# A change to a kernel

A Trainium2 kernel in raw Bass. Each change is traced through the code before it is run; then its result is given, and at the end why.

## The inputs

From the reference program:

~~~python
kernel_name = 'mk_dlrm_tower_d1_rec_r8_c4f279'
~~~

The reference program's inputs, by name, type and shape:

~~~text
dense_ctx: float32 [1024, 16]
ids: int32 [1024, 26]
tbl_0: float32 [1000, 32]
tbl_1: float32 [12500, 32]
tbl_2: float32 [1250, 32]
tbl_3: float32 [1000, 32]
tbl_4: float32 [125000, 32]
tbl_5: float32 [1250, 32]
tbl_6: float32 [1000, 32]
tbl_7: float32 [1250, 32]
tbl_8: float32 [1000, 32]
tbl_9: float32 [1250, 32]
tbl_10: float32 [12500, 32]
tbl_11: float32 [1000, 32]
tbl_12: float32 [1250, 32]
tbl_13: float32 [12500, 32]
tbl_14: float32 [125000, 32]
tbl_15: float32 [12500, 32]
tbl_16: float32 [12500, 32]
tbl_17: float32 [12500, 32]
tbl_18: float32 [12500, 32]
tbl_19: float32 [1250, 32]
tbl_20: float32 [125000, 32]
tbl_21: float32 [1250, 32]
tbl_22: float32 [1000, 32]
tbl_23: float32 [12500, 32]
tbl_24: float32 [1000, 32]
tbl_25: float32 [1000, 32]
W_top1: float32 [272, 512]
b_top1: float32 [512]
W_top2: float32 [512, 256]
b_top2: float32 [256]
W_top3: float32 [256, 1]
L0_rec_W1: float32 [128, 26, 26]
L0_rec_b1: float32 [128]
L0_rec_W2: float32 [128, 128, 26]
L0_rec_b2: float32 [128]
~~~

## The kernel

This version passes the check below. Lines that stand in the diff are not repeated here, as marked.

~~~python
from contextlib import ExitStack
import concourse.bass as bass
from concourse import mybir
F32 = mybir.dt.float32
I32 = mybir.dt.int32
U32 = mybir.dt.uint32
ALU = mybir.AluOpType
ACT = mybir.ActivationFunctionType
B = 1024
F = 26
K = 32
H = 128
DC = 16
N1 = 512
N2 = 256
TILE = 128
NT = B // TILE
Q = TILE // K
# ... lines 19 to 27 stand in the diff
def first(y):
    return 0 if y < A else A
def group(y):
    return 1 if T <= y < A else 2
G1_PAIRS = sum(y + 1 for y in range(T, A))
G1_ROWS = G1_PAIRS + A
G2_PAIRS = sum(y - first(y) + 1 for y in range(F) if group(y) == 2)
G2_ROWS = G2_PAIRS + 1
ROW = [sum(v - first(v) + 1 for v in range(y) if group(v) == group(y)) for y in range(F)]
PCOLS = G1_ROWS + G2_ROWS
L2 = F + 1
L1 = F - T + 1
C1_AT = L2
CSLOTS = L2 + L1
ONES2, ONES1 = F, C1_AT + L1 - 1
CROSS = 9
CROSS_ROWS = [A * min(CROSS, NBF - c) for c in range(0, NBF, CROSS)]
S_ONES1 = L2
S_CROSS = S_ONES1 + 1
S_PACK = S_CROSS + len(CROSS_ROWS)
# ... lines 48 to 55 stand in the diff
MW = MB + 1
def at(i, j):
    return F * i + j if i < CUT else MA + (F - CUT) * (i - CUT) + (j - CUT)
def step_i(i):
    return F if i < CUT else F - CUT
def parts(lo, hi):
    return [(u, v) for u, v in ((lo, min(hi, CUT)), (max(lo, CUT), hi)) if u < v]
def tower_kernel(nc, dense, ids, tables, wt1, bt1, wt2, bt2, wt3, cw1, cb1, cw2, cb2, out):
    with ExitStack() as ctx:
        def sb(name, shape, dt=F32):
            return ctx.enter_context(nc.sbuf_tensor(name, shape, dt))
        def bank(name):
# ... lines 68 to 101 stand in the diff
        ids_all = sb("ids_all", [128, NT, F], I32)
        ids_now = sb("ids_now", [128, 2, F], I32)
        rows = sb("rows", [10, 128])
        cols = sb("cols", [128, 10])
        kb = sb("kb", [128, 2])
        densN = sb("densN", [128, NT, DC])
        densT = sb("densT", [DC, B])
        A1 = sb("A1", [128, 2, N1])
        A1d = sb("A1d", [DC, N1])
        A2 = sb("A2", [128, N1 // 128, N2])
        Y = W2T[0:1, 0:B // H, :].rearrange("p l h -> p (l h)")
# ... lines 113 to 124 stand in the diff
            return len(pC2) if j >= len(pC2) else QUADS + j - max(i for i in range(QUADS) if i % len(pC2) == j)
        ids_loaded = sem("ids_loaded")
        w1_loaded = sem("w1_loaded")
        w2_loaded = sem("w2_loaded")
        rows_loaded = sem("rows_loaded")
        dense_loaded = sem("dense_loaded")
        top_loaded = sem("top_loaded")
        ident_zero = sem("ident_zero")
# ... lines 133 to 139 stand in the diff
        pre_out = sem("pre_out")
        tc_step = sem("tc_step")
        xt_ready = sem("xt_ready")
        bd_ready = sem("bd_ready")
        p_ready = sem("p_ready")
        c2_done = sem("c2_done")
        c1_done = sem("c1_done")
# ... lines 147 to 153 stand in the diff
        h1_out = sem("h1_out")
        h2_psum = sem("h2_psum")
        h2_out = sem("h2_out")
        y_psum = sem("y_psum")
        y_out = sem("y_out")
        stored = sem("stored")
        four = lambda n: [list(range(x, min(x + 4, n))) for x in range(0, n, 4)]
        prep1 = [("cols", [0])] + [("w2t", g) for g in four(F)] + [("m", [l]) for l in range(F)]
# ... lines 162 to 169 stand in the diff
        M_OUT = W2T_OUT + F
        G_BACK = 16 * (2 + len(CROSS_ROWS))
        def prep_bank(i):
            return BANKS1[i % len(BANKS1)] if i < N_PREP1 else BANKS2[(i - N_PREP1) % len(BANKS2)]
        block = ctx.enter_context(nc.Block())
        @block.sync
        def _(sp):
            sp.dma_start(ids_all[:], ids.rearrange("(t p) f -> p t f", p=TILE)).then_inc(ids_loaded, 16)
            sp.dma_start(W2nat, cw2).then_inc(w2_loaded, 16)
            sp.dma_start(W1raw[:], cw1).then_inc(w1_loaded, 16)
            sp.dma_start(rows[0:4, :], bt1.rearrange("(a b) -> a b", b=128)).then_inc(rows_loaded, 16)
            sp.dma_start(rows[4:6, :], bt2.rearrange("(a b) -> a b", b=128)).then_inc(rows_loaded, 16)
            sp.dma_start(rows[6:8, :], wt3.rearrange("(a b) o -> a (b o)", b=128)).then_inc(rows_loaded, 16)
            sp.dma_start(rows[8:9, :], cb1.rearrange("(a b) -> a b", a=1)).then_inc(rows_loaded, 16)
            sp.dma_start(rows[9:10, :], cb2.rearrange("(a b) -> a b", a=1)).then_inc(rows_loaded, 16)
            sp.dma_start(densN[:], dense.rearrange("(t p) f -> p t f", p=TILE)).then_inc(dense_loaded, 16)
# ... lines 186 to 215 stand in the diff
        def _(pool):
            nc.gpsimd.memset(ident[:], 0.0).then_inc(ident_zero, 1)
            pool.wait_ge(ident_zero, 1)
            nc.gpsimd.affine_select(out=ident[:], in_=ident[:], compare_op=ALU.not_equal, fill=1.0, base=0,
                                    pattern=[[-1, 128]], channel_multiplier=1).then_inc(ident_ready, 1)
# ... lines 221 to 243 stand in the diff
        def _(dve):
            dve.wait_ge(w1_loaded, 16)
            w1t = W1raw[:].rearrange("p i j -> p j i")
            nc.vector.tensor_tensor(W1s[:, 0:MA].rearrange("p (i j) -> p i j", j=F), W1raw[:, 0:CUT, :],
                                    w1t[:, 0:CUT, :], ALU.add).then_inc(w1_step, 1)
            nc.vector.tensor_tensor(W1s[:, MA:MB].rearrange("p (i j) -> p i j", j=F - CUT), W1raw[:, CUT:F, CUT:F],
                                    w1t[:, CUT:F, CUT:F], ALU.add).then_inc(w1_step, 1)
            dve.wait_ge(w1_step, 2)
            flat = W1raw[:].rearrange("p i j -> p (i j)")
            nc.vector.tensor_copy(W1s[:, 0:MA:F + 1], flat[:, 0:MA:F + 1]).then_inc(w1_step, 1)
            nc.vector.tensor_copy(W1s[:, MA:MB:F - CUT + 1], flat[:, (F + 1) * CUT::F + 1]).then_inc(w1_step, 1)
            dve.wait_ge(pre_out, 1)
            nc.vector.tensor_copy(W1s[:, MB:MW], cols[:, 8:9]).then_inc(w1_step, 1)
            nc.vector.tensor_scalar(kb[:], cols[:, 8:10], float(K), None, ALU.mult).then_inc(w1_step, 1)
            nc.vector.memset(P[0][:, :, PCOLS - 1:PCOLS], 1.0).then_inc(zeroed, 1)
            for s in range(2):
                nc.vector.memset(BD[s], 0.0).then_inc(zeroed, 1)
            dve.wait_ge(zeroed, 3)
            for s in range(2):
                for q in range(Q):
                    nc.vector.memset(BD[s][K * q:K * q + K, :, q, F], 1.0).then_inc(zeroed, 1)
            dve.wait_ge(pre_out, W2T_OUT)
            nc.vector.memset(Tc, 0.0).then_inc(zeroed, 1)
            dve.wait_ge(zeroed, 4 + 2 * Q)
            dve.wait_ge(w1_step, 6)
            for y in range(F):
                for u, v in parts(first(y), y + 1):
                    r = ROW[y] + u - first(y)
                    nc.vector.tensor_copy(Tc[:, ONES2 if group(y) == 2 else S_ONES1, r:r + v - u],
                                          W1s[:, at(u, y):at(v - 1, y) + 1:step_i(u)])
                for u, v in parts(0, A) if y >= A else []:
                    r = A * ((y - A) % CROSS) + u
                    nc.vector.tensor_copy(Tc[:, S_CROSS + (y - A) // CROSS, r:r + v - u],
                                          W1s[:, at(u, y):at(v - 1, y) + 1:step_i(u)])
            def m_view(offset, *dims):
                return bass.AP(tensor=M.tensor, offset=M.offset + offset, ap=[list(M.ap[0]), *map(list, dims)])
            def t_view(y, z0, z1, r, n):
                at0, row = (0, H) if group(y) == 2 else (S_PACK * H - T * G1_PAIRS, G1_PAIRS)
                return bass.AP(tensor=Tc.tensor, offset=Tc.offset + at0 + row * z0 + r,
                               ap=[list(Tc.ap[0]), [row, z1 - z0], [1, n]])
            def fold():
                dve.wait_ge(pre_out, M_OUT)
                nc.vector.tensor_copy(Tc[:, 0:F, G2_PAIRS], M[:, :, MB])
                for y in range(F):
                    for u, v in parts(first(y), y + 1):
                        r, n = ROW[y] + u - first(y), v - u
                        last = nc.vector.tensor_copy(t_view(y, y, y + 1, r, n),
                                                     m_view(y * MW + at(u, y), (1, 1), (step_i(u), n)))
                        if y < F - 1:
                            last = nc.vector.tensor_tensor(
                                t_view(y, y + 1, F, r, n),
                                m_view((y + 1) * MW + at(u, y), (MW, F - 1 - y), (step_i(u), n)),
                                m_view(y * MW + at(u, y + 1), (1, F - 1 - y), (step_i(u), n)), ALU.add)
                    for u, v in parts(0, A) if y >= A else []:
                        n = y - A + 1
                        last = nc.vector.tensor_tensor(
                            t_view(y, u, v, ROW[y], n),
                            m_view(u * MW + at(A, y), (MW, v - u), (step_i(A), n)),
                            m_view(A * MW + at(u, y), (step_i(u), v - u), (MW, n)), ALU.add)
                last.then_inc(tc_step, 1)
                dve.wait_ge(tc_step, 1)
                for y in range(F):
                    n = y - first(y)
                    if n == 0:
                        continue
                    t = t_view(y, y, F, ROW[y], n)
                    last = nc.vector.tensor_tensor(
                        t, t, m_view(first(y) * MW + at(y, y), (1, F - y), (MW, n)), ALU.add)
                    for u, v in parts(0, A) if y >= A else []:
                        t = t_view(y, u, v, ROW[y], n)
# ... lines 314 to 359 stand in the diff
                for i in range(lo, hi):
                    kind, g = prep[i]
                    src = prep_bank(i)
                    act.wait_ge(pre_psum, i + 1)
                    if kind == "cols":
                        last = nc.scalar.copy(cols[:], src[:, 0:10])
                    elif kind == "w2t":
                        last = nc.scalar.copy(W2T[:, g[0]:g[-1] + 1, :],
                                              src[:, 0:len(g) * H].rearrange("p (l h) -> p l h", h=H))
                    elif kind == "m":
                        last = nc.scalar.copy(M[:, g[0], :], src[:, 0:MW])
                    elif kind == "dense":
                        for x, t in enumerate(g):
                            last = nc.scalar.copy(
                                densT[:, t * TILE:(t + 1) * TILE].rearrange("p (i q) -> p q i", q=Q),
                                src[0:DC, x * TILE:(x + 1) * TILE].rearrange("p (q i) -> p q i", q=Q))
                    else:
# ... lines 377 to 447 stand in the diff
                for i in range(lo, hi):
                    kind, g = prep[i]
                    dst = prep_bank(i)
                    back = i - (len(BANKS1) if i < N_PREP1 else len(BANKS2))
                    if back >= 0:
                        pe.wait_ge(pre_out, back + 1)
                    if kind == "cols":
                        pe.wait_ge(rows_loaded, 16 * 5)
                        last = nc.tensor.transpose(dst[:, 0:10], rows[:], ident[0:10, 0:10])
                    elif kind == "w2t":
                        pe.wait_ge(w2_loaded, 16)
                        for x, l in enumerate(g):
                            last = nc.tensor.transpose(dst[:, x * H:(x + 1) * H], W2nat[:, :, l], ident[:])
                    elif kind == "m":
                        if g[0] == 0:
                            pe.wait_ge(w1_step, 5)
                            pe.wait_ge(pre_out, W2T_OUT)
                        last = nc.tensor.matmul(dst[:, 0:MW], W2T[:, g[0], :], W1s[:], start=True, stop=True)
                    elif kind == "dense":
                        pe.wait_ge(dense_loaded, 16)
                        for x, t in enumerate(g):
                            last = nc.tensor.transpose(dst[0:DC, x * TILE:(x + 1) * TILE], densN[:, t, :], ident[:])
                    else:
                        pe.wait_ge(tc_step, 2)
# ... lines 472 to 483 stand in the diff
                    at1 = Q * L1 * (i % QUAD)
                    mm = nc.tensor.matmul(pC1[j % 2][0:G1_ROWS, at1:at1 + Q * L1].rearrange("p (q l) -> p q l", l=L1),
                                          P[s][:, i, 0:G1_ROWS], BD[s][:, i, :, T:L2], start=True, stop=True)
                    if i % QUAD == QUAD - 1:
                        mm.then_inc(c1_done, 1)
                for i in range(NB):
                    j = i // QUAD
                    if i % QUAD == 0 and not (begin and s == 0 and j < len(pC2)):
                        pe.wait_ge(c2_out, QUADS * t + j + 1 - c2_before(j))
                    at2 = Q * L2 * (i % QUAD)
                    mm = nc.tensor.matmul(c2_bank(j)[0:G2_ROWS, at2:at2 + Q * L2].rearrange("p (q l) -> p q l", l=L2),
# ... lines 495 to 585 stand in the diff
def kernel(**inputs):
    import numpy as _np
    import concourse.bacc as _bacc
    from concourse import mybir as _mybir
    from concourse.bass_utils import run_bass_kernel_spmd as _run
    nc = _bacc.Bacc("TRN2", target_bir_lowering=False, num_devices=1)
    arrays, aps = {}, {}
    for name in _TABLES + _OTHERS:
        a = _np.ascontiguousarray(inputs[name])
        arrays[f"in_{name}"] = a
        aps[name] = nc.dram_tensor(f"in_{name}", a.shape, _mybir.dt.from_np(a.dtype), kind="ExternalInput").ap()
    y = nc.dram_tensor("out_y", (1024, 1), _mybir.dt.float32, kind="ExternalOutput").ap()
    o = {n: aps[n] for n in _OTHERS}
    tower_kernel(nc, o["dense_ctx"], o["ids"], [aps[t] for t in _TABLES], o["W_top1"], o["b_top1"], o["W_top2"],
                 o["b_top2"], o["W_top3"], o["L0_rec_W1"], o["L0_rec_b1"], o["L0_rec_W2"], o["L0_rec_b2"], y)
    r = _run(nc, [arrays], core_ids=[0])
    return r.results[0]["out_y"]
~~~

## The check

Each version is built for the chip and then run in the instruction-level simulator with its race detector on. The run must end, and the outputs must be finite and agree with the reference within bounds. A version can fail by a data race, a semaphore race, a deadlock, NaN or inf, wrong values, a read of memory that it has not written, or a refusal by the build. The simulator fills memory that was never written with NaN and refuses most reads of bytes that still belong to an earlier tile. The race detector takes semaphore waits and drains, with what follows from them, as order. Queue order serves between TensorE's matmuls and transposes, except in the row-tile case below; on another engine it does not order a compute instruction's write after an earlier compute instruction's read, whatever the distance. It also counts as data races, when nothing orders them, two engines on one PSUM bank and 32-partition quadrant, reads included; two matmuls from different row tiles of one tiling mode into one bank and quadrant; and two Pool instructions in which different Q7 cores both read or both write the same 16 partitions, the cores being counted from each operand's start partition. A wait on an engine's compute instruction covers its earlier compute instructions. Most reads of SBUF or PSUM bytes last written under another tensor's name are refused, padding included.

## Change 1, to the kernel above

~~~diff
--- before.py
+++ after.py
@@ -19,9 +19,9 @@
 NB = K
 QUAD = 4
 QUADS = NB // QUAD
-BLOCK = 2 * TILE
-NBLK = B // BLOCK
-HF = F // 2
+NPAIR = NT // 2
+CHUNKS = [(0, 13), (13, 21), (21, F)]
+PIECES = 2
 A = 14
 T = 9
 NBF = F - A
@@ -48,8 +48,6 @@
 N_PACK = (L1 - 1) * G1_PAIRS
 PACKS = -(-N_PACK // 128)
 SLOTS = S_PACK + PACKS
-LAST_PIECES = 2
-LAST = NBLK - 1
 CUT = 13
 MA = CUT * F
 MB = MA + (F - CUT) * (F - CUT)
@@ -68,34 +66,32 @@
             return ctx.enter_context(nc.psum_tensor(name, [128, 512], F32))
         def sem(name):
             return ctx.enter_context(nc.semaphore(name))
-        CS_N = CSLOTS * TILE
         late, end = {}, 0
-        for name, n in (("CS0", CS_N), ("P", NB * PCOLS), ("XT", F * NB), ("TW", SLOTS * H), ("ZT", 2 * BLOCK),
-                        ("H1T", N1 // 128 * BLOCK), ("CS1", CS_N), ("H2T", N2 // 128 * BLOCK)):
+        for name, n in (("P", NB * PCOLS), ("XT", F * NB), ("TW", SLOTS * H), ("GP", PACKS * TILE),
+                        ("GX", len(CROSS_ROWS) * TILE), ("ZT", 2 * TILE), ("H1T", N1), ("H2T", N2)):
             late[name] = (end, end + n)
             end += n
-        M0, TC0 = late["P"][0], late["CS1"][0]
-        assert M0 + F * MW <= TC0 and TC0 + SLOTS * H <= end
+        assert F * MW <= end
         arena = sb("arena", [128, end])
         def cut(name, pattern, **sizes):
             return arena[:, late[name][0]:late[name][1]].rearrange(pattern, **sizes)
-        CS = [cut("CS0", "p (l b) -> p l b", b=TILE), cut("CS1", "p (l b) -> p l b", b=TILE)]
+        M = arena[:, 0:F * MW].rearrange("p (l c) -> p l c", c=MW)
         TW = cut("TW", "p (s h) -> p s h", h=H)
-        M = arena[:, M0:M0 + F * MW].rearrange("p (l c) -> p l c", c=MW)
-        Tc = arena[:, TC0:TC0 + SLOTS * H].rearrange("p (s c) -> p s c", c=H)
-        W2nat = arena[:, TC0:TC0 + H * F].rearrange("p (i l) -> p i l", l=F)
-        H1T = cut("H1T", "p (c b) -> p c b", b=BLOCK)
-        H2T = cut("H2T", "p (c b) -> p c b", b=BLOCK)
-        ZT = cut("ZT", "p (c b) -> p c b", b=BLOCK)
+        GP = cut("GP", "p (c b) -> p c b", b=TILE)
+        GX = cut("GX", "p (c b) -> p c b", b=TILE)
+        ZT = cut("ZT", "p (c b) -> p c b", b=TILE)
+        H1T = cut("H1T", "p (c b) -> p c b", b=TILE)
+        H2T = cut("H2T", "p (c b) -> p c b", b=TILE)
         P = [sb("P0", [128, NB, PCOLS])[:], cut("P", "p (i c) -> p i c", c=PCOLS)]
         BD = [sb("BD0", [128, NB, Q, L2])[:], sb("BD1", [128, NB, Q, L2])[:]]
         XT = [sb("XT0", [128, F, NB])[:], cut("XT", "p (f i) -> p f i", i=NB)]
+        CS = sb("CS", [128, CSLOTS, TILE])
+        Tc = sb("Tc", [128, SLOTS, H])[:]
+        W2nat = Tc[:, 0:F, :].rearrange("p s c -> p (s c)").rearrange("p (i l) -> p i l", l=F)
         W2T = sb("W2T", [128, F, H])
         E = sb("E", [128, 2, F, K])
-        GX = sb("GX", [CROSS * A, len(CROSS_ROWS), BLOCK])
-        GP = sb("GP", [128, PACKS, BLOCK])
-        packed = nc.dram_tensor("packed", (2, N_PACK, TILE), F32, kind="Internal").ap()
-        crossed = nc.dram_tensor("crossed", (2, NBF * A, TILE), F32, kind="Internal").ap()
+        packed = nc.dram_tensor("packed", (N_PACK, TILE), F32, kind="Internal").ap()
+        crossed = nc.dram_tensor("crossed", (NBF * A, TILE), F32, kind="Internal").ap()
         W1raw = sb("W1raw", [128, F, F])
         W1s = sb("W1s", [128, MW])
         ident = sb("ident", [128, 128])
@@ -113,12 +109,7 @@
         pC2 = [bank("pC2a"), bank("pC2b"), bank("pC2c")]
         pC1 = [bank("pC1a"), bank("pC1b")]
         pZ = bank("pZ")
-        pH = [bank("pHa"), bank("pHb")]
-        H1B = {0: pH, LAST: [pH[0]], LAST + 1: [pH[0]]}
-        H2B = {0: pH[0], LAST: pH[1], LAST + 1: pC2[0]}
-        YB = {0: pH[1], LAST: pC1[0], LAST + 1: pC2[1]}
-        def cols_of(s):
-            return slice(0, BLOCK) if s is None else slice(TILE * s, TILE * (s + 1))
+        pH1, pH2 = bank("pH1"), bank("pH2")
         def c2_bank(j):
             return pC2[j % len(pC2)]
         def c2_before(j):
@@ -133,7 +124,7 @@
         ident_ready = sem("ident_ready")
         ids_staged = sem("ids_staged")
         gathers_begun = sem("gathers_begun")
-        gathered = [[sem(f"gathered_{h}_{s}") for h in ("low", "high")] for s in ("even", "odd")]
+        gathered = [[sem(f"gathered_{c}_{s}") for c in range(len(CHUNKS))] for s in ("even", "odd")]
         zeroed = sem("zeroed")
         w1_step = sem("w1_step")
         pre_psum = sem("pre_psum")
@@ -147,7 +138,7 @@
         c2_out = sem("c2_out")
         c1_out = sem("c1_out")
         g_stored = sem("g_stored")
-        g_back = [sem("g_back_even"), sem("g_back_odd")]
+        g_back = sem("g_back")
         z_psum = sem("z_psum")
         z_out = sem("z_out")
         h1_psum = sem("h1_psum")
@@ -162,8 +153,8 @@
         prep1 += [("dense", g) for g in four(NT)]
         prep2 = [("tw", g) for g in four(SLOTS)]
         prep = prep1 + prep2
-        BANKS1 = [*pC2, *pC1, pZ, *pH]
-        BANKS2 = [pZ, *pH]
+        BANKS1 = [*pC2, *pC1, pZ, pH1, pH2]
+        BANKS2 = [pZ, pH1, pH2]
         N_PREP1 = len(prep1)
         N_PREP = len(prep)
         W2T_OUT = 1 + len(four(F))
@@ -186,30 +177,25 @@
             sp.dma_start(A1[:], wt1[0:2 * H, :].rearrange("(c p) n -> p c n", p=128)).then_inc(top_loaded, 16)
             sp.dma_start(A1d[:], wt1[2 * H:2 * H + DC, :]).then_inc(top_loaded, 16)
             sp.dma_start(A2[:], wt2.rearrange("(c p) n -> p c n", p=128)).then_inc(top_loaded, 16)
-            def repack(n, s):
-                t = 2 * n + s
+            def repack(t):
                 sp.wait_ge(c1_out, QUADS * (t + 1))
-                sp.dma_start(packed[s].rearrange("(l r) b -> r l b", r=G1_PAIRS),
-                             CS[s][0:G1_PAIRS, C1_AT:C1_AT + L1 - 1, :]).then_inc(g_stored, 16)
-                sp.dma_start(crossed[s].rearrange("(l r) b -> r l b", r=A),
-                             CS[s][G1_PAIRS:G1_ROWS, C1_AT + A - T:C1_AT + L1 - 1, :]).then_inc(g_stored, 16)
+                sp.dma_start(packed.rearrange("(l r) b -> r l b", r=G1_PAIRS),
+                             CS[0:G1_PAIRS, C1_AT:C1_AT + L1 - 1, :]).then_inc(g_stored, 16)
+                sp.dma_start(crossed.rearrange("(l r) b -> r l b", r=A),
+                             CS[G1_PAIRS:G1_ROWS, C1_AT + A - T:C1_AT + L1 - 1, :]).then_inc(g_stored, 16)
                 sp.wait_ge(g_stored, 32 * (t + 1))
                 whole = N_PACK // 128
-                sp.dma_start(GP[:, 0:whole, cols_of(s)],
-                             packed[s][0:128 * whole].rearrange("(c p) b -> p c b", p=128)).then_inc(g_back[s], 16)
-                sp.dma_start(GP[0:N_PACK - 128 * whole, whole, cols_of(s)],
-                             packed[s][128 * whole:N_PACK]).then_inc(g_back[s], 16)
+                sp.dma_start(GP[:, 0:whole, :],
+                             packed[0:128 * whole].rearrange("(c p) b -> p c b", p=128)).then_inc(g_back, 16)
+                sp.dma_start(GP[0:N_PACK - 128 * whole, whole, :], packed[128 * whole:N_PACK]).then_inc(g_back, 16)
                 for c, r in enumerate(CROSS_ROWS):
-                    sp.dma_start(GX[0:r, c, cols_of(s)],
-                                 crossed[s][A * CROSS * c:A * CROSS * c + r]).then_inc(g_back[s], 16)
-            for s in range(2):
-                repack(0, s)
-            with sp.Fori(1, LAST) as n:
+                    sp.dma_start(GX[0:r, c, :], crossed[A * CROSS * c:A * CROSS * c + r]).then_inc(g_back, 16)
+            repack(0)
+            repack(1)
+            with sp.Fori(1, NPAIR) as n:
                 for s in range(2):
-                    repack(n, s)
-            for s in range(2):
-                repack(LAST, s)
-            sp.wait_ge(y_out, NBLK + 1)
+                    repack(2 * n + s)
+            sp.wait_ge(y_out, NT)
             sp.dma_start(out.rearrange("b o -> o b"), Y).then_inc(stored, 16)
             sp.wait_ge(stored, 16)
         @block.gpsimd
@@ -221,23 +207,23 @@
             pool.wait_ge(ids_loaded, 16)
             def tile(n, s, begin):
                 if not begin:
-                    for h in range(2):
-                        pool.wait_ge(gathered[s][h], 16 * HF * n)
+                    for c, (u, v) in enumerate(CHUNKS):
+                        pool.wait_ge(gathered[s][c], 16 * (v - u) * n)
                 nc.gpsimd.tensor_copy(ids_now[:, s, :],
                                       ids_all[:, bass.ds(2 * n + s, 1), :].rearrange("p o f -> p (o f)")
                                       ).then_inc(ids_staged, 1)
                 pool.wait_ge(ids_staged, 2 * n + s + 1)
                 if not begin:
-                    pool.wait_ge(xt_ready, 2 * (2 * n + s - 1))
+                    pool.wait_ge(xt_ready, len(CHUNKS) * (2 * n + s - 1))
                 pool.sem_inc(gathers_begun, 1)
-                for f in range(F):
+                for f, c in ((f, c) for c, (u, v) in enumerate(CHUNKS) for f in range(u, v)):
                     nc.gpsimd.indirect_dma_start(
                         out=E[:, s, f, :], out_offset=None, in_=tables[f],
                         in_offset=bass.IndirectOffsetOnAxis(ap=ids_now[:, s, f:f + 1].bitcast(U32), axis=0),
-                    ).then_inc(gathered[s][f // HF], 16)
+                    ).then_inc(gathered[s][c], 16)
             for s in range(2):
                 tile(0, s, True)
-            with pool.Fori(1, NBLK) as n:
+            with pool.Fori(1, NPAIR) as n:
                 for s in range(2):
                     tile(n, s, False)
         @block.vector
@@ -314,46 +300,47 @@
                         last = nc.vector.tensor_tensor(
                             t, t, m_view(y * MW + at(u, A), (step_i(u), v - u), (1, n)), ALU.add)
                 last.then_inc(tc_step, 1)
-            def tile(n, s, begin, pieces=1):
+            def tile(n, s, begin):
                 t = 2 * n + s
-                def layout(h):
-                    f = slice(HF * h, HF * (h + 1))
-                    dve.wait_ge(gathered[s][h], 16 * HF * (n + 1))
-                    nc.vector.transpose(XT[s][:, f].rearrange("p f i -> p (f i)"),
-                                        E[:, s, f].rearrange("p f k -> p (f k)")).then_inc(xt_ready, 1)
-                    dve.wait_ge(xt_ready, 2 * t + h + 1)
-                    if h == 0 and not begin:
+                def layout(c):
+                    u, v = CHUNKS[c]
+                    dve.wait_ge(gathered[s][c], 16 * (v - u) * (n + 1))
+                    nc.vector.transpose(XT[s][:, u:v].rearrange("p f i -> p (f i)"),
+                                        E[:, s, u:v].rearrange("p f k -> p (f k)")).then_inc(xt_ready, 1)
+                    dve.wait_ge(xt_ready, len(CHUNKS) * t + c + 1)
+                    if c == 0 and not begin:
                         dve.wait_ge(c2_done, QUADS * (t - 1))
                     for q in range(Q):
                         r = slice(K * q, K * q + K)
-                        last = nc.vector.tensor_copy(BD[s][r, :, q, f], XT[s][r, f].rearrange("p f i -> p i f"))
+                        last = nc.vector.tensor_copy(BD[s][r, :, q, u:v], XT[s][r, u:v].rearrange("p f i -> p i f"))
                     return last
-                def products(h, i0, i1):
+                def products(c, i0, i1):
                     x_if = XT[s][:, :, i0:i1].rearrange("p f i -> p i f")
-                    u, v = (0, min(A, HF)) if h == 0 else (min(A, HF), A)
-                    nc.vector.tensor_copy(P[s][:, i0:i1, G1_PAIRS + u:G1_PAIRS + v], x_if[:, :, u:v])
-                    for y in range(HF * h, HF * (h + 1)):
+                    u, v = CHUNKS[c]
+                    if u < A:
+                        nc.vector.tensor_copy(P[s][:, i0:i1, G1_PAIRS + u:G1_PAIRS + min(v, A)], x_if[:, :, u:min(v, A)])
+                    for y in range(u, v):
                         r = ROW[y] + (G1_ROWS if group(y) == 2 else 0)
                         w = y - first(y) + 1
                         last = nc.vector.tensor_tensor(
                             P[s][:, i0:i1, r:r + w], x_if[:, :, first(y):y + 1],
                             XT[s][:, y, i0:i1].unsqueeze(2).broadcast_to([128, i1 - i0, w]), ALU.mult)
                     return last
-                layout(0)
-                products(0, 0, NB)
-                layout(1).then_inc(bd_ready, 1)
-                for i in range(pieces):
-                    products(1, NB // pieces * i, NB // pieces * (i + 1)).then_inc(p_ready, 1)
+                for c in range(len(CHUNKS) - 1):
+                    layout(c)
+                    products(c, 0, NB)
+                c = len(CHUNKS) - 1
+                layout(c).then_inc(bd_ready, 1)
+                for i in range(PIECES):
+                    products(c, NB // PIECES * i, NB // PIECES * (i + 1)).then_inc(p_ready, 1)
             tile(0, 0, True)
             fold()
             dve.wait_ge(tc_step, 2)
             nc.vector.memset(P[1][:, :, PCOLS - 1:PCOLS], 1.0).then_inc(zeroed, 1)
             tile(0, 1, True)
-            with dve.Fori(1, LAST) as n:
+            with dve.Fori(1, NPAIR) as n:
                 for s in range(2):
                     tile(n, s, False)
-            tile(LAST, 0, False)
-            tile(LAST, 1, False, pieces=LAST_PIECES)
         @block.scalar
         def _(act):
             def empty(lo, hi):
@@ -377,71 +364,56 @@
                         last = nc.scalar.copy(TW[:, g[0]:g[-1] + 1, :],
                                               src[:, 0:len(g) * H].rearrange("p (s h) -> p s h", h=H))
                     last.then_inc(pre_out, 1)
-            def tile(n, s):
+            def tile(t):
                 for j in range(QUADS):
-                    act.wait_ge(c1_done, QUADS * (2 * n + s) + j + 1)
-                    nc.scalar.copy(CS[s][0:G1_ROWS, C1_AT:CSLOTS, Q * QUAD * j:Q * QUAD * (j + 1)].rearrange("p l b -> p b l"),
+                    act.wait_ge(c1_done, QUADS * t + j + 1)
+                    nc.scalar.copy(CS[0:G1_ROWS, C1_AT:CSLOTS, Q * QUAD * j:Q * QUAD * (j + 1)].rearrange("p l b -> p b l"),
                                    pC1[j % 2][0:G1_ROWS, 0:QUAD * Q * L1].rearrange("p (b l) -> p b l", l=L1)
                                    ).then_inc(c1_out, 1)
                 for j in range(QUADS):
-                    act.wait_ge(c2_done, QUADS * (2 * n + s) + j + 1)
-                    nc.scalar.copy(CS[s][0:G2_ROWS, 0:L2, Q * QUAD * j:Q * QUAD * (j + 1)].rearrange("p l b -> p b l"),
+                    act.wait_ge(c2_done, QUADS * t + j + 1)
+                    nc.scalar.copy(CS[0:G2_ROWS, 0:L2, Q * QUAD * j:Q * QUAD * (j + 1)].rearrange("p l b -> p b l"),
                                    c2_bank(j)[0:G2_ROWS, 0:QUAD * Q * L2].rearrange("p (b l) -> p b l", l=L2)
                                    ).then_inc(c2_out, 1)
-            def z_rows(turn, s=None):
-                act.wait_ge(z_psum, turn + 1)
+            def z_rows(t):
+                act.wait_ge(z_psum, t + 1)
                 for d in range(2):
-                    last = nc.scalar.activation(ZT[:, d, cols_of(s)], pZ[:, BLOCK * d:BLOCK * (d + 1)][:, cols_of(s)],
-                                                ACT.Identity, bias=kb[:, d:d + 1])
+                    last = nc.scalar.activation(ZT[:, d, :], pZ[:, TILE * d:TILE * (d + 1)], ACT.Identity,
+                                                bias=kb[:, d:d + 1])
                 last.then_inc(z_out, 1)
-            def mlp1(turn, banks_before, k=0, s=None):
-                w = BLOCK if s is None else TILE
-                per = 512 // w
-                for c, src in enumerate(H1B[k]):
-                    act.wait_ge(h1_psum, banks_before + c + 1)
-                    for d in range(per):
-                        last = nc.scalar.activation(H1T[:, per * c + d, cols_of(s)], src[:, w * d:w * (d + 1)], ACT.Relu,
-                                                    bias=cols[:, per * c + d:per * c + d + 1])
-                    last.then_inc(h1_out, 1)
-            def mlp2(turn, k=0, s=None):
-                w = BLOCK if s is None else TILE
-                act.wait_ge(h2_psum, turn + 1)
-                for d in range(2):
-                    last = nc.scalar.activation(H2T[:, d, cols_of(s)], H2B[k][:, w * d:w * (d + 1)], ACT.Relu,
+            def mlp1(t):
+                act.wait_ge(h1_psum, t + 1)
+                for d in range(N1 // 128):
+                    last = nc.scalar.activation(H1T[:, d, :], pH1[:, TILE * d:TILE * (d + 1)], ACT.Relu,
+                                                bias=cols[:, d:d + 1])
+                last.then_inc(h1_out, 1)
+            def mlp2(t):
+                act.wait_ge(h2_psum, t + 1)
+                for d in range(N2 // 128):
+                    last = nc.scalar.activation(H2T[:, d, :], pH2[:, TILE * d:TILE * (d + 1)], ACT.Relu,
                                                 bias=cols[:, 4 + d:5 + d])
                 last.then_inc(h2_out, 1)
-            def mlp3(turn, n, k=0, s=None):
-                act.wait_ge(y_psum, turn + 1)
-                for x, t in enumerate(range(2) if s is None else [s]):
-                    last = nc.scalar.copy(
-                        Y[:, bass.ds(n * BLOCK + t * TILE, TILE)].rearrange("p (q i) -> p i q", q=Q),
-                        YB[k][0:1, x * TILE:(x + 1) * TILE].rearrange("p (i q) -> p i q", q=Q))
-                last.then_inc(y_out, 1)
+            def mlp3(t):
+                act.wait_ge(y_psum, t + 1)
+                nc.scalar.copy(Y[:, bass.ds(t * TILE, TILE)].rearrange("p (q i) -> p i q", q=Q),
+                               pH2[0:1, N2:N2 + TILE].rearrange("p (i q) -> p i q", q=Q)).then_inc(y_out, 1)
+            def turn(t):
+                tile(t)
+                mlp1(t - 1)
+                mlp2(t - 1)
+                z_rows(t)
+                mlp3(t - 1)
             empty(0, N_PREP1)
-            tile(0, 0)
+            tile(0)
             empty(N_PREP1, N_PREP)
-            tile(0, 1)
             z_rows(0)
-            with act.Fori(1, LAST) as n:
-                tile(n, 0)
-                mlp1(n - 1, 2 * (n - 1))
-                tile(n, 1)
-                mlp2(n - 1)
-                z_rows(n)
-                mlp3(n - 1, n - 1)
-            tile(LAST, 0)
-            mlp1(LAST - 1, 2 * (LAST - 1))
-            z_rows(LAST, 0)
-            mlp2(LAST - 1)
-            mlp3(LAST - 1, LAST - 1)
-            tile(LAST, 1)
-            mlp1(LAST, 2 * LAST, LAST, 0)
-            z_rows(LAST + 1, 1)
-            mlp2(LAST, LAST, 0)
-            mlp1(LAST + 1, 2 * LAST + 1, LAST + 1, 1)
-            mlp3(LAST, LAST, LAST, 0)
-            mlp2(LAST + 1, LAST + 1, 1)
-            mlp3(LAST + 1, LAST, LAST + 1, 1)
+            turn(1)
+            with act.Fori(1, NPAIR) as n:
+                for s in range(2):
+                    turn(2 * n + s)
+            mlp1(NT - 1)
+            mlp2(NT - 1)
+            mlp3(NT - 1)
         @block.tensor
         def _(pe):
             def fill(lo, hi):
@@ -472,12 +444,12 @@
                         for x, s in enumerate(g):
                             last = nc.tensor.transpose(dst[:, x * H:(x + 1) * H], Tc[:, s, :], ident[:])
                     last.then_inc(pre_psum, 1)
-            def tile(n, s, begin, pieces=1):
+            def tile(n, s, begin):
                 t = 2 * n + s
                 pe.wait_ge(bd_ready, t + 1)
                 for i in range(NB):
-                    if i % (NB // pieces) == 0:
-                        pe.wait_ge(p_ready, t + i // (NB // pieces) + 1)
+                    if i % (NB // PIECES) == 0:
+                        pe.wait_ge(p_ready, PIECES * t + i // (NB // PIECES) + 1)
                     j = i // QUAD
                     if i % QUAD == 0 and not (begin and s == 0 and j < len(pC1)):
                         pe.wait_ge(c1_out, QUADS * t + j + 1 - len(pC1))
@@ -495,91 +467,71 @@
                                           P[s][:, i, G1_ROWS:PCOLS], BD[s][:, i, :, :], start=True, stop=True)
                     if i % QUAD == QUAD - 1:
                         mm.then_inc(c2_done, 1)
-            def z_rows(quads, back, s=None):
-                pe.wait_ge(c2_out, quads)
-                pe.wait_ge(c1_out, quads)
-                z1, z2 = pZ[:, 0:BLOCK][:, cols_of(s)], pZ[:, BLOCK:2 * BLOCK][:, cols_of(s)]
-                apart = late["CS1"][0] - late["CS0"][0]
-                def mm(z, slot, moving, start=False, stop=False):
-                    return nc.tensor.matmul(z, TW[0:moving.shape[0], slot, :], moving, start=start, stop=stop,
-                                            skip_group_check=True)
-                def from_cs(z, slot, rows_, c, **flags):
-                    if s is None:
-                        z = z.rearrange("p (s b) -> p s b", s=2)
-                        v = CS[0][0:rows_, c, :]
-                        v = bass.AP(tensor=v.tensor, offset=v.offset, ap=[list(v.ap[0]), [apart, 2], [1, TILE]])
-                    else:
-                        v = CS[s][0:rows_, c, :]
-                    return mm(z, slot, v, **flags)
+            Z1, Z2 = pZ[:, 0:TILE], pZ[:, TILE:2 * TILE]
+            def z_mm(z, slot, moving, start=False, stop=False):
+                return nc.tensor.matmul(z, TW[0:moving.shape[0], slot, :], moving, start=start, stop=stop,
+                                        skip_group_check=True)
+            def z_unpacked(t):
+                pe.wait_ge(c1_out, QUADS * (t + 1))
+                pe.wait_ge(c2_out, QUADS * (t + 1))
                 for l in range(F):
-                    from_cs(z2, l, G2_ROWS, l, start=(l == 0))
-                from_cs(z1, ONES2, G2_PAIRS, ONES2)
-                from_cs(z1, S_ONES1, G1_PAIRS, ONES1)
-                for t in range(2) if s is None else [s]:
-                    pe.wait_ge(g_back[t], back)
+                    z_mm(Z2, l, CS[0:G2_ROWS, l, :], start=(l == 0))
+                z_mm(Z1, ONES2, CS[0:G2_PAIRS, ONES2, :])
+                z_mm(Z1, S_ONES1, CS[0:G1_PAIRS, ONES1, :])
+            def z_packed(t):
+                pe.wait_ge(g_back, G_BACK * (t + 1))
+                for c, r in enumerate(CROSS_ROWS):
+                    z_mm(Z1, S_CROSS + c, GX[0:r, c, :], stop=(c == len(CROSS_ROWS) - 1))
                 for c in range(PACKS):
-                    mm(z2, S_PACK + c, GP[0:min(128, N_PACK - 128 * c), c, cols_of(s)], stop=(c == PACKS - 1))
-                for c, r in enumerate(CROSS_ROWS):
-                    last = mm(z1, S_CROSS + c, GX[0:r, c, cols_of(s)], stop=(c == len(CROSS_ROWS) - 1))
+                    r = min(128, N_PACK - 128 * c)
+                    last = z_mm(Z2, S_PACK + c, GP[0:r, c, :], stop=(c == PACKS - 1))
                 last.then_inc(z_psum, 1)
-            def mlp1(turn, n, k=0, s=None):
-                pe.wait_ge(z_out, turn + 1)
-                w = BLOCK if s is None else TILE
-                per = 512 // w
-                dense_cols = densT[:, bass.ds(n * BLOCK + (s or 0) * TILE, w)]
+            def mlp1(t):
+                pe.wait_ge(z_out, t + 1)
                 for c in range(N1 // 128):
-                    o = H1B[k][c // per][:, w * (c % per):w * (c % per + 1)]
+                    o = pH1[:, TILE * c:TILE * (c + 1)]
                     m = slice(128 * c, 128 * (c + 1))
-                    nc.tensor.matmul(o, A1[:, 0, m], ZT[:, 0, cols_of(s)], start=True, stop=False)
-                    nc.tensor.matmul(o, A1[:, 1, m], ZT[:, 1, cols_of(s)], start=False, stop=False)
-                    last = nc.tensor.matmul(o, A1d[:, m], dense_cols, start=False, stop=True)
-                    if c % per == per - 1:
-                        last.then_inc(h1_psum, 1)
-            def mlp2(turn, banks, k=0, s=None):
-                w = BLOCK if s is None else TILE
-                pe.wait_ge(h1_out, banks)
+                    nc.tensor.matmul(o, A1d[:, m], densT[:, bass.ds(t * TILE, TILE)], start=True, stop=False)
+                    nc.tensor.matmul(o, A1[:, 0, m], ZT[:, 0, :], start=False, stop=False)
+                    last = nc.tensor.matmul(o, A1[:, 1, m], ZT[:, 1, :], start=False, stop=True)
+                last.then_inc(h1_psum, 1)
+            def mlp2(t):
+                pe.wait_ge(h1_out, t + 1)
                 for d in range(N2 // 128):
                     for c in range(N1 // 128):
-                        last = nc.tensor.matmul(H2B[k][:, w * d:w * (d + 1)], A2[:, c, 128 * d:128 * (d + 1)],
-                                                H1T[:, c, cols_of(s)], start=(c == 0), stop=(c == N1 // 128 - 1))
+                        last = nc.tensor.matmul(pH2[:, TILE * d:TILE * (d + 1)], A2[:, c, 128 * d:128 * (d + 1)],
+                                                H1T[:, c, :], start=(c == 0), stop=(c == N1 // 128 - 1))
                 last.then_inc(h2_psum, 1)
-            def mlp3(turn, k=0, s=None):
-                w = BLOCK if s is None else TILE
-                pe.wait_ge(h2_out, turn + 1)
+            def mlp3(t):
+                pe.wait_ge(h2_out, t + 1)
                 for d in range(N2 // 128):
-                    last = nc.tensor.matmul(YB[k][0:1, 0:w], cols[:, 6 + d:7 + d], H2T[:, d, cols_of(s)],
+                    last = nc.tensor.matmul(pH2[0:1, N2:N2 + TILE], cols[:, 6 + d:7 + d], H2T[:, d, :],
                                             start=(d == 0), stop=(d == N2 // 128 - 1))
                 last.then_inc(y_psum, 1)
-            Q_BLK = 2 * QUADS
+            def turn(n, s, begin):
+                t = 2 * n + s
+                tile(n, s, begin)
+                mlp1(t - 1)
+                z_unpacked(t)
+                mlp2(t - 1)
+                z_packed(t)
+                mlp3(t - 1)
             pe.wait_ge(ident_ready, 1)
             fill(0, N_PREP1)
             pe.wait_ge(pre_out, N_PREP1)
             tile(0, 0, True)
             fill(N_PREP1, N_PREP)
-            tile(0, 1, True)
             pe.wait_ge(pre_out, N_PREP)
+            z_unpacked(0)
+            z_packed(0)
             pe.wait_ge(top_loaded, 16 * 3)
-            z_rows(Q_BLK, G_BACK)
-            with pe.Fori(1, LAST) as n:
-                tile(n, 0, False)
-                mlp1(n - 1, n - 1)
-                tile(n, 1, False)
-                mlp2(n - 1, 2 * n)
-                z_rows(Q_BLK * (n + 1), G_BACK * (n + 1))
-                mlp3(n - 1)
-            tile(LAST, 0, False)
-            mlp1(LAST - 1, LAST - 1)
-            z_rows(Q_BLK * LAST + QUADS, G_BACK * NBLK, 0)
-            mlp2(LAST - 1, 2 * LAST)
-            mlp3(LAST - 1)
-            tile(LAST, 1, False, LAST_PIECES)
-            mlp1(LAST, LAST, LAST, 0)
-            z_rows(Q_BLK * NBLK, G_BACK * NBLK, 1)
-            mlp2(LAST, 2 * LAST + 1, LAST, 0)
-            mlp1(LAST + 1, LAST, LAST + 1, 1)
-            mlp3(LAST, LAST, 0)
-            mlp2(LAST + 1, 2 * LAST + 2, LAST + 1, 1)
-            mlp3(LAST + 1, LAST + 1, 1)
+            turn(0, 1, True)
+            with pe.Fori(1, NPAIR) as n:
+                for s in range(2):
+                    turn(n, s, False)
+            mlp1(NT - 1)
+            mlp2(NT - 1)
+            mlp3(NT - 1)
 _TABLES = [f"tbl_{f}" for f in range(26)]
 _OTHERS = ["dense_ctx", "ids", "W_top1", "b_top1", "W_top2", "b_top2", "W_top3",
            "L0_rec_W1", "L0_rec_b1", "L0_rec_W2", "L0_rec_b2"]
~~~

### Trace

1. Hunks in order.
- Constants: `BLOCK`, `NBLK`, `HF`, `LAST`, `LAST_PIECES` go; `NPAIR = 4`, three `CHUNKS` and `PIECES = 2` arrive.
- Allocation: `arena` is relaid as P, XT, TW, GP, GX, ZT, H1T, H2T. `M` now starts at 0. `GP` and `GX` move from their own tensors into `arena`. `CS` becomes one tensor outside it, and `Tc`/`W2nat` get their own tensor. `packed` and `crossed` lose their index.
- PSUM: `pH1, pH2` replace `pH`; y shares `pH2`.
- Semaphores: `gathered` is per chunk, `g_back` is single.
- SP: `repack(t)`. Pool: gathers per chunk. DVE: three chunks per tile, last products in two pieces.
- ACT and PE: one `turn` per 128-row tile, z split into `z_unpacked` and `z_packed`.

2. Sizes. G1_PAIRS = 10+11+12+13+14 = 60, G1_ROWS = 74. G2_PAIRS = 45+78 = 123, G2_ROWS = 124, PCOLS = 198. L2 = 27, L1 = 18, CSLOTS = 45. N_PACK = 17·60 = 1020, PACKS = 8. CROSS_ROWS = [126, 42]. S_PACK = 30, SLOTS = 38. MA = 338, MB = 507, MW = 508.

3. Arena offsets in fp32 elements: P 0–6336, XT 6336–7168, TW 7168–12032, GP 12032–13056, GX 13056–13312, ZT to 13568, H1T to 14080, H2T to 14336. `M = arena[:, 0:F * MW]` covers 0–13208, so `assert F * MW <= end` holds. M therefore lies over P[1], XT[1], TW, all of GP, and GX up to 13208. Each needs an order against the last read of M.

4. Space. Does the new layout fit? Arena 57344 B, P0 25344, BD 27648, XT0 3328, CS 23040, Tc 19456, W2T 13312, E 6656, and the small printed tensors come to about 197.8 kB. The usable space in the Trainium skill's SBUF page is about 208 KiB, or 212992 B. The printed allocation lines fit. Banks: 3+2+1+2 = 8.

5. Who reads M last? DVE `fold()`, called after `tile(0, 0, True)`. Its first loop reads `m_view(y * MW + ...)` and `m_view((y + 1) * MW + ..., (MW, F - 1 - y), ...)`, reaching rows of M up to l = 25, elements 12700–13207. Its second loop reads `m_view(first(y) * MW + at(y, y), (1, F - y), (MW, n))`; for y = 25 that reaches rows 14 to 24. Its end is marked by `last.then_inc(tc_step, 1)`, value 2.

6. P[1] and XT[1]: DVE has `dve.wait_ge(tc_step, 2)` before the memset of P[1] and before `tile(0, 1, True)`. Closed by that wait.

7. TW: ACT's "tw" copies wait on `pre_psum`, which PE raises after `pe.wait_ge(tc_step, 2)`. So TW is written after the fold. Closed.

8. GP and GX: what orders SP's first writes after the fold? The writer is `repack(0)`: `sp.wait_ge(c1_out, QUADS * (t + 1))`, i.e. c1_out >= 8; two stores; `sp.wait_ge(g_stored, 32 * (t + 1))`, i.e. 32; then `sp.dma_start(GP[:, 0:whole, :], ...)`. c1_out reaches 8 in ACT's `tile(0)`, which stands before `empty(N_PREP1, N_PREP)`. ACT's `tile(0)` waits on c1_done 1..8, from PE's `tile(0, 0, True)`. That waits on bd_ready >= 1, p_ready >= 1 and 2, and c1_out for bank reuse. DVE gives bd_ready and p_ready in `tile(0, 0, True)`, before `fold()`. No link in this chain comes from an instruction at or after the fold.

9. Could another SP wait carry the order? The printed SP code goes from the three `top_loaded` DMAs straight to `repack`, and in `repack(0)` SP waits only on c1_out and g_stored. Neither depends on tc_step. The stores read CS, which needs only ACT. So nothing orders the loads into 12032–13208 against the fold's reads.

10. Do the bytes really meet? GP[:, 0:7, :] covers 12032–12928 on 128 partitions. M row 24 is 12192–12699 and row 25 starts at 12700. Fold's first loop at y = 0 reads rows 1 to 25 at column `at(0, 0)` = 0: elements 12192 and 12700, inside GP. `nc.vector.tensor_copy(Tc[:, 0:F, G2_PAIRS], M[:, :, MB])` also reads 12192+507 = 12699. The overlap is real. In the earlier code GP and GX were separate tensors, so this conflict is new.

11. CS single-buffered: does ACT `tile(t+1)` overwrite what SP or PE still reads? ACT's `turn(t)` contains `z_rows(t)` with `act.wait_ge(z_psum, t + 1)`. PE raises that after `pe.wait_ge(g_back, G_BACK * (t + 1))`, G_BACK = 64, which implies both stores and all four loads of tile t. The same chain protects `packed`, `crossed`, GP and GX between tiles. `z_psum` closes it.

12. pZ: `z_unpacked(t)` follows `mlp1(t - 1)`, whose `pe.wait_ge(z_out, t + 1)` with argument t-1 asks z_out >= t, so ACT has left the bank. The start on l = 0 clears the bank's bits; Z1's first matmul then overwrites, as the Trainium skill's PSUM page states for clear bits. Later ones accumulate.

13. pH2: `mlp2(t)` waits h1_out >= t+1, and ACT's `mlp1(t)` follows `mlp3(t-1)`. `mlp3` waits h2_out before writing columns 256–383, and its start clears bits only after the mlp2 groups are complete. Closed.

14. DVE and Pool counts. t = 2: `xt_ready` >= 3·1 covers tile 0's transposes; `c2_done` >= 8 frees P[0] and BD[0]. t = 7: `xt_ready` >= 18 and `c2_done` >= 48. PE's p_ready waits at t = 7 are 15 and 16, the last values. Chunk sizes 13, 8, 5 match the gather waits.

15. Deadlock: at t = 1, PE has already done z(0), so ACT's `z_rows(0)` passes and `turn(1)` starts; PE's tile 1 waits c1_out >= 7 first. In a middle turn, t = 4, ACT enters after y_psum >= 3, raised in PE's `turn` 3. After the loops `mlp1(7)` waits z_out >= 8, given by turn 7. No cycle found.

16. Weighing. The one fault is SP's `repack(0)` loads into GP and GX racing with DVE's fold reads of M in the same arena bytes. The missing order holds on every schedule, and the detector goes by waits, so it should report it whether or not the timing damages the weights. Wrong values could follow only behind that. The forecast is a data race in SBUF between the SP DMA and the Vector engine.

Verdict before the run: it fails with a data race (chance of passing: 4 in 100).

### Result

The version failed with a data race.

~~~text
RaceCondition: Single-core race (core 0)
WRITE(arena) without proper synchronization with prior op READ(arena) which is DVE instruction #118, but this WRITE is only synchronized with DVE instructions through #117. The current op is SDMA packets on HWDGE queue of SP (qSPDynamicHW) engines 0,1,2,3,4,5,6,7,8,9,10,11,12,13,14,15 (#14 on engine 0).
Prior Instruction I-630 : DVE TensorCopy wait:S[pre_out]>=34 out=[dt.float32@Tc_set+123:[[4864, 128], [128, 26]]] in=[dt.float32@arena_set+507:[[14336, 128], [508, 26]]] 
Current Instruction I-68 :  SP DMACopy wait:S[g_stored]>=32 out=[dt.float32@arena_set+12032:[[14336, 128], [128, 7], [1, 128]]] in=[dt.float32@packed_set:[[128, 128], [16384, 7], [1, 128]]] queue=qSPDynamicHW mode=Copy oob_is_err=True cce_op=AluOpType.bypass single_packet=False ant_dge_precooked=True  update:S[g_back]+=16
~~~

## Trying a fix

Steps 8 to 10 found this: I-68 loads `GP` at arena 12032 after `g_stored` 32 only, while fold's copy I-630, DVE #118, reads `M` at 507 plus 508 per row. `GX` shares the gap. SP needs `tc_step` 2 before either load.

~~~diff
--- before.py
+++ after.py
@@ -191,4 +191,5 @@
                 for c, r in enumerate(CROSS_ROWS):
                     sp.dma_start(GX[0:r, c, :], crossed[A * CROSS * c:A * CROSS * c + r]).then_inc(g_back, 16)
+            sp.wait_ge(tc_step, 2)
             repack(0)
             repack(1)
~~~

Value 2 sits on fold's last instruction, so the wait covers every DVE read of `M` and both regions' loads. Fold needs `pre_out` from ACT and nothing from SP's repack, so no cycle arises. Later loads follow in SP's order. `ZT`, `H1T` and `H2T` start at 13312, past the 13208 end of `M`. A second hidden fault in the reordered turns is the remaining risk; the recounted handshakes close, so passing is likely. Chance of passing: 89 in 100.

The patched version passed the check.

The run confirms that waiting for `tc_step` 2 closes the race in the simulator; the patched version was not run on a chip. The wait cures the fault but orders more than needed: standing before `repack(0)`, it also holds the stores to `packed` and `crossed`, giving up their overlap with the fold. After the wait on `g_stored` would do. "after `g_stored` 32 only" is false: `sp.wait_ge(c1_out, QUADS * (t + 1))` precedes it.

## Why change 1 failed

The deciding rule, from the check, is that between a DMA and the Vector engine only waits and drains, with what follows from them, give order. Before the change `GP` and `GX` were tensors of their own, so these loads needed no order against the fold.

A chip is exposed too: the Trainium skill's overview calls unsynced concurrent access to the same memory a real hazard. A load landing before a fold read would put activations into `Tc`.

The trace in hindsight. The forecast was right. Steps 8 to 10 decided it, and they hold. The result settles whether some unseen wait ordered SP after the fold: none did. The pass of the patched version supports the closings in steps 11 to 15 in the simulator only.

To carry over. When a buffer moves into an arena shared with set-up data, find the last reader of those bytes and trace the new writer's waits back to an increment at or after that read, for DMA writers as well as engines.
